# A change to a kernel

A Trainium2 kernel in raw Bass. Each change is traced through the code before it is run; then its result is given, and at the end why.

## The inputs

From the reference program:

~~~python
kernel_name = 'mk_decoder_postln_d2_seqx_r8_8e0897'
~~~

The reference program's inputs, by name, type and shape:

~~~text
x: float32 [4, 256, 256]
ctx_512: float32 [4, 512, 64]
L0_attn_Wq: float32 [256, 256]
L0_attn_Wk: float32 [256, 256]
L0_attn_Wv: float32 [256, 256]
L0_attn_Wo: float32 [256, 256]
L0_xattn_Wq: float32 [2048, 256]
L0_xattn_w_kc_q: float32 [16, 128, 192]
L0_xattn_w_kc_kv: float32 [16, 128, 64]
L0_xattn_W_qr: float32 [16, 192, 64]
L0_xattn_W_kr: float32 [16, 64, 64]
L0_xattn_Wo: float32 [256, 2048]
L0_ffn_gate_w: float32 [8, 256]
L0_ffn_w13: float32 [8, 512, 256]
L0_ffn_w2: float32 [8, 256, 256]
L0_ffn_sw1: float32 [256, 256]
L0_ffn_sw2: float32 [256, 256]
L0_ffn_sw3: float32 [256, 256]
L0_ffn_expert_bias: float32 [8]
L1_attn_w_qkv: float32 [768, 256]
L1_attn_q_norm_w: float32 [256]
L1_attn_k_norm_w: float32 [256]
L1_attn_w_o: float32 [256, 256]
L1_xattn_Wq: float32 [2048, 256]
L1_xattn_w_kc_q: float32 [16, 128, 192]
L1_xattn_w_kc_kv: float32 [16, 128, 64]
L1_xattn_W_qr: float32 [16, 192, 64]
L1_xattn_W_kr: float32 [16, 64, 64]
L1_xattn_Wo: float32 [256, 2048]
L1_ffn_gate_w: float32 [32, 256]
L1_ffn_Wg: float32 [32, 256, 96]
L1_ffn_Wu: float32 [32, 256, 96]
L1_ffn_Wd: float32 [32, 96, 256]
L1_ffn_cWg: float32 [16, 256, 128]
L1_ffn_cWu: float32 [16, 256, 128]
L1_ffn_cWd: float32 [16, 128, 256]
~~~

## The kernel

This version passes the check below. Parts that the changes do not touch are left out, as marked.

~~~python
from contextlib import ExitStack
import numpy as np
import concourse.bass as bass
from concourse import mybir
F32 = mybir.dt.float32
F32R = mybir.dt.float32r
BF16 = mybir.dt.bfloat16
I32 = mybir.dt.int32
U32 = mybir.dt.uint32
ALU = mybir.AluOpType
ACT = mybir.ActivationFunctionType
AX = mybir.AxisListType
P = 128
B, S, D = 4, 256, 256
NT = B * S // P
DC = D // P
# ... lines 17 to 21 left out
E0, HID = 8, 256
# ... lines 23 to 35 left out
def program(nc, a, out):
    ctx = ExitStack()
    with ctx:
        rounded_buffers = {}
        def rat(kb, n):
            if (kb, n) not in rounded_buffers:
                with nc.sbuf_tensor(f"below_rounded{len(rounded_buffers)}", [P, int(kb * 256)], F32), \
                        nc.sbuf_tensor(f"rounded_at_{int(kb * 1024)}_{n}", [P, n], F32R) as t:
                    rounded_buffers[kb, n] = t[:, :]
            return rounded_buffers[kb, n]
        with nc.sbuf_tensor("mem", [P, 53120], F32) as mem:
            pass
        pp = [ctx.enter_context(nc.psum_tensor(f"ps{i}", [P, 1024], F32)) for i in range(4)]
        ps = [pp[i // 2][:, i % 2 * 512:(i % 2 + 1) * 512] for i in range(8)]
        def sem(name):
            return ctx.enter_context(nc.semaphore(name))
        def at(kb, n, dt=F32, pattern=None, **k):
            words = n if dt != BF16 else n // 2
            v = mem[:, int(kb * 256):int(kb * 256) + words]
            v = v if dt == F32 else v.bitcast(dt)
            return v.rearrange(pattern, **k) if pattern else v
        XW = at(0, NT * ROW, pattern="p (t d) -> p t d", t=NT)
        X = XW[:, :, 0:D]
        XT = at(8.5, DC * B * S, pattern="p (c s) -> p c s", c=DC)
        ident = at(204, P)
        identb = at(204.5, P, BF16)
        small = at(17, 7 * 256)
        KV = at(24, B * KC * 2 * DK, pattern="p (n c d) -> p n c d", c=2, d=DK)
        KH, KL = ([rat(kb + 2 * b, L) for b in range(B)] for kb in (32, 192))
        QS = [rat(40 + 2 * h, B * S // 2) for h in range(H)]
        PW = at(72, NPAIR * D, pattern="p (g n) -> p g n", g=NPAIR)
        PR = [at(kb, L) for kb in (80, 82, 84, 86, 200, 202)]
        SB = [[1, 2, 7], [0, 1, 2, 7]]
        CT = [at(kb, NPAIR * B * S, pattern="p (g s) -> p g s", g=NPAIR) for kb in (136, 136)]
# ... lines 70 to 105 left out
        q_a, q_c, q_d = sem("q_exponents"), sem("q_rounded"), sem("q_clipped")
        declare("sw", "route", "a1w", "a1tab", "a1n", "x1proj", "x1fold", "x1q", "x1tab")
        f_log, f_sig, f_hot = sem("f_logits"), sem("f_scores"), sem("f_onehots")
        f_wt, f_wt_ev = sem("f_wT_psum"), sem("f_wT_ready")
# ... lines 110 to 116 stand in the diff
        a1_pad, a1_vpad, a1_tev_d = sem("a1_padding"), sem("a1_value_padding"), sem("a1_kT_ready")
        a1_vh, a1_mb, a1_rc, a1_t = sem("a1_values_ready"), sem("a1_mask_ready"), sem("a1_recip"), sem("a1_probsT")
        a1_ca, a1_cd, a1_pv = sem("a1_probsT_act"), sem("a1_probsT_dve"), sem("a1_pv")
        a1_nm, a1_ao = sem("a1_normed"), sem("a1_out_ready")
# ... lines 121 to 160 left out
        NW8, EARLY8 = 24, 8
# ... lines 162 to 164 left out
        late8 = [at(kb, 512, BF16) for kb in [120 + i for i in range(16)]]
        rawa, expa, rnda = [at(152, 512), at(154, 512)], [at(156, 512), at(158, 512)], [at(82, 512, BF16), at(83, 512, BF16)]
        w13T = at(104, DC * E0 * 2 * HID, BF16, "p (c n) -> p c n", c=DC)
        w2T = at(120, 2 * E0 * D, BF16, "p (c n) -> p c n", c=2)
        mrow = at(40, 2 * E0 * B * S, BF16, "p (m s) -> p m s", m=2 * E0)
        q8 = at(72, 2 * NT * D, BF16, "p (s t d) -> p s t d", s=4, t=4)
        qT8 = at(94, 2 * DC * B * S, BF16, "p (s c t) -> p s c t", s=4, c=DC)
        shT = at(86, 2 * B * S, pattern="p (m s) -> p m s", m=2)
        QM = [at(160 + 16 * i, E0 * DC * 512, BF16, "p (e c s) -> p e c s", e=E0, c=DC) for i in range(2)]
        HM = [at(kb, E0 * DC * 512, BF16, "p (e c s) -> p e c s", e=E0, c=DC) for kb in (136, 160, 176, 104)]
# ... lines 175 to 181 stand in the diff
        blkP = [col(16) for _ in range(2)]
        limita = [col(3 * 16).rearrange("p (v b) -> p v b", v=3) for _ in range(2)]
        limitw = [ps[0][:, 48 * i:48 * i + 48].rearrange("p (v b) -> p v b", v=3) for i in range(2)]
        limit_of = col(3)
        score0, choice0 = (col(NT * E0).rearrange("p (t e) -> p t e", e=E0) for _ in range(2))
# ... lines 187 to 189 left out
        hot0 = col(2 * NT * E0).rearrange("p (j t e) -> p j t e", j=2, t=NT)
        hot0b = col(NT * E0).bitcast(BF16).rearrange("p (j t e) -> p j t e", j=2, t=NT)
        prod0 = col(2 * NT * E0).rearrange("p (j t e) -> p j t e", j=2, t=NT)
# ... lines 193 to 195 left out
        wo1 = [at(kb, 2 * D, pattern="p (c n) -> p c n", c=2) for kb in (134, 202)]
# ... lines 197 to 200 left out
        qS, kS = ([at(kb + 4 * b, 4 * S, pattern="p (c s) -> p c s", c=4) for b in range(B)] for kb in (40, 56))
# ... lines 202 to 204 left out
        qh, ra = [at(kb, 512) for kb in (120, 122)], at(124, 512)
        pr1 = [at(120 + 2 * i, 512) for i in range(6)]
        PT1 = [at(kb, 512) for kb in (132, 136, 138, 140)]
# ... lines 208 to 243 left out
        sg1, ab1 = (at(kb, 2 * 256, pattern="p (i n) -> p i n", i=2) for kb in (35, 37))
# ... lines 245 to 249 left out
        lg1, score1, rw1, rank1 = (at(kb, NT * E1, pattern="p (t e) -> p t e", e=E1) for kb in (47, 48, 49, 60))
        hot1, prod1 = (at(kb, NT * K1 * E1, pattern="p (t j e) -> p t j e", j=K1, e=E1) for kb in (50, 54))
# ... lines 252 to 257 left out
        counts, tiles_of, start_of, end_of, shift_of = (at(61 + 0.125 * i, 1) for i in range(5))
        from_start, from_end, inside = (at(62 + 0.25 * i, 64) for i in range(3))
        table = at(63, 4 * 64, pattern="p (k i) -> p k i", k=4)
# ... lines 261 to 266 stand in the diff
                return copy(T1a[:, k::2, :], src[:, :].rearrange("p (h d) -> p h d", d=DK))
            if k < 4:
                return copy(T1b[0:64, k - 2::2, :], src[0:64, :].rearrange("p (h d) -> p h d", d=DK))
# ... lines 270 to 280 left out
        def _(sp):
            def blocks_of(v):
                return v.rearrange("(k p) d -> p k d", p=P)
            load(sp, "xT", XT, a["xT"])
# ... lines 285 to 300 left out
            for k in range(NW8):
# ... lines 302 to 306 left out
                if k == EARLY8:
                    sp.wait_ge(ld["route"], 80)
                    sp.dma_start(blocks_of(sums[0])[:, NT:NT + 1, :], empty_row[:, 0:D].unsqueeze(1)).then_inc(s_fill, 16)
                    sp.dma_start(blocks_of(sums[1]), empty_row[:, 0:D].unsqueeze(1).to_broadcast([P, NT + 1, D])).then_inc(s_fill, 16)
                sp.dma_start(raww[k % 3], a["f0_w"][:, k, :]).then_inc(raw_ld[k % 3], 16)
                if k >= EARLY8:
                    b0, b1 = 17 * (k - EARLY8), min(17 * (k - EARLY8) + 17, DUMMY + 1)
                    sp.dma_start(blocks_of(slots)[:, b0:b1, :], empty_row.unsqueeze(1).to_broadcast([P, b1 - b0, ROW])).then_inc(s_fill, 16)
            sp.wait_ge(o_ready, 2 * NT)
            load(sp, "sw", sw1T, a["f0_sw1"])
            load(sp, "sw", sw3T, a["f0_sw3"])
            load(sp, "sw", sw2T, a["f0_sw2"])
            load(sp, "a1n", nw1, a["a1_norm"])
            sp.wait_ge(f_wt_ev, NW8 // 2)
            sp.wait_ge(f_wt, NW8 // 2)
            sp.wait_ge(f_up, 4)
# ... lines 323 to 368 left out
        def _(pe):
            def output_and_layernorm(n, product, router=None):
# ... lines 371 to 379 left out
                def logits(t):
                    dst, gate, done, per = router
# ... lines 382 to 384 left out
                    for c in range(DC):
                        mm = pe.matmul(dst(t), XT[:, c, t * P:(t + 1) * P], gate[:, c, :],
                                       start=c == 0, stop=c == DC - 1)
                    if (t + 1) % per == 0:
                        mm.then_inc(done, 1)
# ... lines 390 to 528 left out
            def fold_outputs(bank, kckv, wo):
                for g in range(NPAIR // 2):
                    dst = bank()
# ... lines 532 to 537 left out
            def queries_layer0(half):
# ... lines 539 to 541 left out
                for p in range(NPAIR):
# ... lines 543 to 547 left out
                    for c in range(DC):
                        mm = pe.matmul(ps[SB[0][k % 3]][:, :], NW[:, c, p * P:(p + 1) * P],
                                       XT[:, c, half * 512:(half + 1) * 512], start=c == 0, stop=c == DC - 1)
# ... lines 551 to 597 left out
            def cross_attention_out(lay):
                def product(t, bank):
                    pe.wait_ge(x_ctx, UNITS // 4 * lay + (NPAIR if t < 2 else UNITS // 4))
                    for p in range(NPAIR):
                        mm = pe.matmul(bank, CT[lay][:, p, t * P:(t + 1) * P], PW[:, p, :], start=p == 0, stop=p == NPAIR - 1)
                    return mm
                return product
            def weights_turned(f, bank, parts, copied):
                pe.wait_ge(q_d, 2 * f + 2)
                pe.wait_ge(f_wt_ev, copied)
                dst = bank[:, :].bitcast(BF16).rearrange("p (c n) -> p c n", c=DC)
                for kk in range(2):
                    for r in range(2):
                        for c in range(DC):
                            o = kk * 256 + r * P
                            mm = pe.transpose(dst[:, c, o:o + P], parts[kk][:, r * 256 + c * P:r * 256 + (c + 1) * P], identb)
                mm.then_inc(f_wt, 1)
            def early_weights(f):
                weights_turned(f, ps[1 if f < 3 else 3], [rndw[(2 * f + kk) % 4] for kk in range(2)], f)
            def experts_layer0():
                pe.wait_ge(xT_ready, 2 * NT)
                pe.wait_ge(q_d, NW8)
# ... lines 620 to 631 stand in the diff
                    mm.then_inc(f_mr, 1)
                def token_transposes(s):
                    pe.wait_ge(q_d, NW8 + 2 * s + 2)
                    if s >= 2:
                        pe.wait_ge(f_qt_ev, s - 1)
                    dst = ps[6 + s % 2][:, :].bitcast(BF16).rearrange("p (c t) -> p c t", c=DC)
                    for t in range(4):
# ... lines 639 to 692 stand in the diff
                    for e in range(E0):
                        for c in range(2):
                            mm = pe.matmul(bank, HM[2 * (t // 4) + j][:, e, c, (t % 4) * P:(t % 4 + 1) * P],
                                           w2T[:, c, e * D:(e + 1) * D], start=False, stop=j == c == 1 and e == E0 - 1)
                return mm
            def window_attention():
# ... lines 699 to 709 left out
                for t in range(NT):
# ... lines 711 to 714 left out
                    for c in range(DC):
                        pe.matmul(ps[2 * (t % 2)][:, :], XT[:, c, t * P:(t + 1) * P], wqkv[:, c, 0:512],
                                  start=c == 0, stop=c == DC - 1)
                    for c in range(DC):
                        mm = pe.matmul(ps[2 * (t % 2) + 1][:, 0:D], XT[:, c, t * P:(t + 1) * P], wqkv[:, c, 512:768],
# ... lines 720 to 729 left out
                for m in range(PAIRS1 + 3):
                    if m < PAIRS1:
# ... lines 732 to 740 left out
                        for hh in [0] * (KEEP_FIRST if m < 3 else KEEP) + [0, 1]:
                            pe.matmul(ps[2 * (m % 2) + hh], identb, mask.unsqueeze(1).to_broadcast([P, g, 512 // g]), start=True, stop=False,
# ... lines 743 to 780 left out
            def window_attention_out(t, bank):
                pe.wait_ge(a1_ao, 12 * (t // 2) + (12 if t % 2 else 4))
                for c in range(4):
                    mm = pe.matmul(bank, aT1[:, c, t * P:(t + 1) * P], wo1[c // 2][:, c % 2, :], start=c == 0, stop=c == 3)
                return mm
            def fold_layer1():
                f = [FOLDS0]
                def bank():
# ... lines 789 to 794 left out
                fold_outputs(bank, kckv_1, wo_1)
                pe.wait_ge(ld["x1fold"], 32)
                for g in range(NPAIR // 2):
                    for v in range(2):
                        dst, r = bank(), slice(64 * v, 64 * v + 64)
# ... lines 800 to 811 left out
                for h in range(H):
                    dst = bank()
# ... lines 814 to 948 left out
        def _(dve):
            def step(ins):
                link(dve, dve_step, "dve", ins)
            def output_and_layernorm(n):
                def normalise(t):
                    g = NT * n + t
                    dve.wait_ge(rstd_ready, g + 1)
                    dve.tensor_scalar(X[:, t, :], X[:, t, :], aggr[:, t, 0:1], rstd[:, t:t + 1],
                                      ALU.subtract, ALU.mult).then_inc(xn_ready, 1)
# ... lines 958 to 974 left out
            def channel_attention():
# ... lines 976 to 978 left out
                def neg_max(b):
# ... lines 980 to 982 left out
                    dve.tensor_scalar(a0nm[:, b, :], a0nm[:, b, :], SC0, None, ALU.mult).then_inc(a0_max, 1)
# ... lines 984 to 986 left out
                for b in range(B):
                    dve.wait_ge(a0_exp, b + 1)
                    step(dve.reciprocal(a0rec[:, b, :], a0sum[:, b, :]))
                    for m in range(DC):
                        last = dve.tensor_scalar(A0[b % 2][:, m, :], A0[b % 2][:, m, :], a0rec[:, b, m:m + 1], None, ALU.mult)
# ... lines 992 to 1003 left out
            def low_queries(k, bank):
                dve.wait_ge(x_qhi, k + 1)
                for hh in range(2):
                    r, o = slice(64 * hh, 64 * hh + 64), slice(64 - 64 * hh, 128 - 64 * hh)
                    q = QS[2 * (k % NPAIR) + hh]
                    last = dve.tensor_tensor(q[o, :], ps[bank][r, :], q[r, :].bitcast(F32), ALU.subtract)
                last.then_inc(x_qlo, 1)
            def cross_attention(lay, first, end):
                u0, g0 = UNITS * lay, UNITS // 4 * lay
                for i in range(first, end + 4):
# ... lines 1014 to 1032 left out
                    if lay == 0:
                        k, part = EARLY8 + i // 5, i % 5
                        if k < NW8 and part < 3:
                            exponents(k, raww[k % 3], part)
                        if EARLY8 < k <= NW8 and part >= 3:
# ... lines 1038 to 1040 left out
            def exponents(k, src, part=None):
                pw = blkP[k % 2]
                ex, limits = (expw[k % 2], limitw[k % 2]) if k < NW8 else (expa[k % 2], limita[k % 2])
                if part in (None, 0):
                    if k < NW8:
# ... lines 1046 to 1049 left out
                if part in (None, 1):
                    step(dve.tensor_reduce(pw, by_block(ex), AX.X, ALU.max))
                    step(dve.tensor_tensor(limits, pw.unsqueeze(1).to_broadcast([P, 3, 16]),
                                           limit_of.unsqueeze(2).to_broadcast([P, 3, 16]), ALU.mult))
                if part in (None, 2):
                    dve.scalar_tensor_tensor(by_block(ex), by_block(ex), 1.5 * 2.0 ** 20, per_block(limits[:, 2, :]),
                                             ALU.mult, ALU.max).then_inc(q_a, 1)
            def quantised(k, src, dst):
                ex, r, pw, limits = expa[k % 2], rnda[k % 2], blkP[k % 2], limita[k % 2]
                step(dve.tensor_scalar(ex.bitcast(I32), src.bitcast(I32), 0x7F800000, None, ALU.bitwise_and))
                step(dve.tensor_reduce(pw, by_block(ex), AX.X, ALU.max))
                step(dve.tensor_tensor(limits, pw.unsqueeze(1).to_broadcast([P, 3, 16]),
                                       limit_of.unsqueeze(2).to_broadcast([P, 3, 16]), ALU.mult))
                step(dve.scalar_tensor_tensor(by_block(ex), by_block(ex), 1.5 * 2.0 ** 20, per_block(limits[:, 2, :]),
                                              ALU.mult, ALU.max))
                step(dve.tensor_tensor(src, ex, src, ALU.add))
                step(dve.tensor_tensor(r, src, ex, ALU.subtract))
                step(dve.tensor_tensor(by_block(r), by_block(r), per_block(limits[:, 0, :]), ALU.min))
                dve.tensor_tensor(by_block(dst), by_block(r), per_block(limits[:, 1, :]), ALU.max).then_inc(q_d, 1)
            def per_block(v):
                return v.unsqueeze(2).to_broadcast([P, 16, BLK])
            def clipped(k, r, dst, part=None):
                limits = limitw[k % 2] if k < NW8 else limita[k % 2]
# ... lines 1073 to 1075 left out
                if part in (None, 1):
                    dve.tensor_tensor(by_block(dst), by_block(r), per_block(limits[:, 1, :]), ALU.max).then_inc(q_d, 1)
            def experts_layer0():
                dve.wait_ge(ld["route"], 80)
                dve.wait_ge(f_sig, 1)
                bias = bias0.unsqueeze(1).to_broadcast([P, NT, E0])
# ... lines 1082 to 1089 left out
                for j in range(2):
                    last = dve.tensor_tensor(hot0[:, j, :, :], iota[:, 0:E0].unsqueeze(1).to_broadcast([P, NT, E0]),
                                             pick0[:, :, j:j + 1].to_broadcast([P, NT, E0]), ALU.is_equal)
                step(last)
                dve.tensor_copy(hot0b.rearrange("p j t e -> p (j t e)"), hot0.rearrange("p j t e -> p (j t e)")).then_inc(f_hot, 1)
                for j in range(2):
                    last = dve.tensor_tensor(prod0[:, j, :, :], hot0[:, j, :, :], score0, ALU.mult)
                step(last)
                step(dve.tensor_reduce(top0, prod0, AX.X, ALU.add))
                step(dve.tensor_tensor(den0, top0[:, 0, :], top0[:, 1, :], ALU.add))
                step(dve.tensor_scalar(den0, den0, 1e-20, None, ALU.add))
                step(dve.reciprocal(den0, den0))
                step(dve.tensor_tensor(top0, top0, den0.unsqueeze(1).to_broadcast([P, 2, NT]), ALU.mult))
# ... lines 1103 to 1134 stand in the diff
                    j, t0 = s % 2, 4 * (s // 2) + 2 * (n % 2)
                    for t in range(2):
                        last = dve.tensor_scalar(rawa[k % 2][:, t * D:(t + 1) * D], X[:, t0 + t, :],
# ... lines 1138 to 1169 stand in the diff
                dve.tensor_copy(maskb, mask1).then_inc(a1_mb, 1)
                hf = HD1 // 2
                def turned(t):
                    dve.wait_ge(a1_tp, t + 1)
                    dve.tensor_copy(kS[t // 2][:, :, (t % 2) * P:(t % 2 + 1) * P],
                                    ps[5 + 2 * (t % 2)].rearrange("p (c s) -> p c s", c=4)).then_inc(a1_tev_d, 1)
                for t in range(NT + 2):
                    if t < NT:
                        dve.wait_ge(a1_rs, t + 1)
                        for a2 in range(2):
                            last = dve.scalar_tensor_tensor(qh[t % 2][:, a2 * D:(a2 + 1) * D], ps[2 * (t % 2)][:, a2 * D:(a2 + 1) * D],
                                                            rs1[:, t, a2:a2 + 1], nw1[:, a2, :], ALU.mult, ALU.mult)
# ... lines 1182 to 1185 left out
                        for lo, hi in ((0, hf), (hf, 0)):
                            last = dve.tensor_tensor(rot[:, :, lo:lo + hf], src[:, :, hi:hi + hf],
                                                     rope1[:, 1, t % 2:t % 2 + 1, lo:lo + hf].to_broadcast([P, 32, hf]), ALU.mult)
                        step(dve.tensor_tensor(ra.rearrange("p (h d) -> p h d", d=HD1), src,
                                               rope1[:, 0, t % 2:t % 2 + 1, :].to_broadcast([P, 32, HD1]), ALU.mult))
# ... lines 1191 to 1196 left out
                    if t >= 2:
                        turned(t - 2)
                for m in range(PAIRS1 + 4):
# ... lines 1200 to 1206 left out
                    if m < PAIRS1:
                        b, kind, i, g = window_pair(m)
                        dve.wait_ge(a1_s, m + 1)
                        dve.tensor_reduce(mx1[m % 4][:, 0:2 * g], pp[m % 2][:, :].rearrange("p (g w) -> p g w", g=2 * g),
# ... lines 1211 to 1239 left out
            def rotated_queries(half):
# ... lines 1241 to 1243 left out
                for k in range(half * NPAIR, (half + 1) * NPAIR):
                    if k >= 2:
                        dve.wait_ge(x_q2, k - 1)
                    for ch in range(3):
                        q = 3 * k + ch
                        dve.wait_ge(x_q1, q + 1)
                        bank = ps[SB[1][q % 4]]
                        for v in range(2):
                            if ch != 1:
                                last = dve.tensor_tensor(QR[k % 2][:, ch, v, :].rearrange("p (b s) -> p b s", b=2),
                                                         bank[:, :].rearrange("p (b s) -> p b s", b=2),
                                                         qtab[:, v, ch, :].unsqueeze(1).to_broadcast([P, 2, S]), ALU.mult)
                                continue
                            for hh in range(2):
                                r = slice(64 * hh, 64 * hh + 64)
                                last = dve.tensor_tensor(QR[k % 2][64 * v:64 * v + 64, 1, hh, :].rearrange("p (b s) -> p b s", b=2),
                                                         bank[r, :].rearrange("p (b s) -> p b s", b=2),
                                                         qtab[r, v, 1, :].unsqueeze(1).to_broadcast([64, 2, S]), ALU.mult)
# ... lines 1262 to 1265 left out
            def route_layer1(b):
                two = slice(2 * b, 2 * b + 2)
                wide = [P, 2, K1, E1]
# ... lines 1269 to 1271 left out
                dve.tensor_tensor(lg1[:, two, :], lg, red1[:, two].unsqueeze(2).to_broadcast([P, 2, E1]), ALU.subtract).then_inc(e_cent, 1)
# ... lines 1273 to 1280 left out
                step(dve.tensor_tensor(hot1[:, two, :, :], iota.unsqueeze(1).unsqueeze(1).to_broadcast(wide),
                                       XW[:, two, EX:EX + K1].unsqueeze(3).to_broadcast(wide), ALU.is_equal))
# ... lines 1283 to 1286 left out
                step(dve.tensor_tensor(prod1[:, two, :, :], hot1[:, two, :, :], rw1[:, two, :].unsqueeze(2).to_broadcast(wide), ALU.mult))
# ... lines 1288 to 1290 left out
                step(dve.tensor_tensor(XW[:, two, WT:WT + K1], XW[:, two, WT:WT + K1],
                                       den1[:, two].unsqueeze(2).to_broadcast([P, 2, K1]), ALU.mult))
                dve.wait_ge(e_rank, b + 1)
                step(dve.tensor_tensor(rank1[:, two, :], ps[RB[b]][:, 64:128].rearrange("p (t e) -> p t e", e=E1),
                                       region.unsqueeze(1).to_broadcast([P, 2, E1]), ALU.add))
                step(dve.tensor_tensor(prod1[:, two, :, :], hot1[:, two, :, :], rank1[:, two, :].unsqueeze(2).to_broadcast(wide), ALU.mult))
                step(dve.tensor_reduce(posf[:, two, :], prod1[:, two, :, :], AX.X, ALU.add))
                dve.tensor_copy(pos[:, two, :], posf[:, two, :]).then_inc(e_pos, 1)
            def tables_layer1():
# ... lines 1300 to 1313 left out
                dve.scalar_tensor_tensor(table[r, 3, :], iota_tile, shift_of[r, :], inside[r, :], ALU.add, ALU.mult).then_inc(e_rhs, 1)
# ... lines 1315 to 1318 left out
                dve.tensor_scalar(where[:, 2, :], ps[3][:, 192:256], float(P), float(DUMMY * P), ALU.mult, ALU.add).then_inc(e_tabs, 1)
            def experts_layer1():
# ... lines 1321 to 1327 left out
                def acts(i):
# ... lines 1329 to 1333 left out
                    dve.scalar_tensor_tensor(ab1[:, i % 2, I1:I1 + IC1], both[:, I1:I1 + IC1], 0.05, sg1[:, i % 2, I1:I1 + IC1],
                                             ALU.mult, ALU.mult).then_inc(e_a, 1)
# ... lines 1336 to 1341 left out
                def weighted(i):
# ... lines 1343 to 1346 left out
                    dve.tensor_scalar(y1[:, i % 4, :], ps[6 + i % 2][:, 0:D], wt1[:, i % 4:i % 4 + 1], None, ALU.mult).then_inc(e_y, 1)
# ... lines 1348 to 1355 left out
                def normalise(t):
                    dve.wait_ge(rstd_ready, 5 * NT + t + 1)
                    dve.tensor_scalar(X[:, t, :], X[:, t, :], aggr[:, t, 0:1], rstd[:, t:t + 1],
                                      ALU.subtract, ALU.mult).then_inc(xn_ready, 1)
# ... lines 1360 to 1382 left out
            experts_layer0()
# ... lines 1384 to 1397 left out
        def _(act):
            def fold_copied(k):
                act.wait_ge(fold_mm, k + 1)
                folded(k, lambda dst, src: act.activation(dst, src, ACT.Copy)).then_inc(fold_ev_0, 1)
            def output_and_layernorm(n):
                if n == SUBLAYERS - 1:
                    return
                for t in range(-2 if n == 0 else 0, NT):
# ... lines 1406 to 1414 left out
                    act.activation(XT[:, :, t * P:(t + 1) * P],
                                   ps[4 + t % 2][:, 0:D].rearrange("p (c s) -> p c s", c=DC), ACT.Copy)\
                       .then_inc(xT_ready, 1)
            def channel_attention():
                for t in range(NT):
                    act.wait_ge(a0_qk, t + 1)
                    act.activation(qk[:, t, :], ps[t % 2][:, :], ACT.Copy).then_inc(a0_qk_ev, 1)
# ... lines 1422 to 1431 left out
                for b in range(B):
# ... lines 1433 to 1435 left out
                    act.activation(oT0[:, :, b * S:(b + 1) * S],
                                   ps[2 + b % 2][:, :].rearrange("p (m s) -> p m s", m=DC), ACT.Copy).then_inc(a0_o_ev, 1)
            def high_queries(k, bank):
                for hh in range(2):
                    r = slice(64 * hh, 64 * hh + 64)
                    last = act.activation(QS[2 * (k % NPAIR) + hh][r, :], ps[bank][r, :], ACT.Copy)
                last.then_inc(x_qhi, 1)
            def cross_attention(lay, first, end):
                u0, g0 = UNITS * lay, UNITS // 4 * lay
                for i in range(first, end + 9):
# ... lines 1446 to 1454 left out
                    if i % 4 == 0 and first <= 4 * g:
                        b, p = g // NPAIR, g % NPAIR
                        act.wait_ge(x_pv, g0 + g + 1)
                        act.activation(CT[lay][:, p, b * S:(b + 1) * S], ps[5 + g % 2][:, 0:S], ACT.Copy).then_inc(x_ctx, 1)
                    j = i - 4
                    if first <= j < end and (lay == 0 or j % 2 == 0):
# ... lines 1461 to 1464 left out
                        act.activation(PT[g % 2][:, :, j % 2, (j // 2 % 2) * P:(j // 2 % 2 + 1) * P],
                                       ps[3 + j % 2][:, :].rearrange("p (k s) -> p k s", k=KC), ACT.Copy)\
# ... lines 1467 to 1473 left out
            def weights_copied(f, bank):
                act.wait_ge(f_wt, f + 1)
                dst = w13T[:, :, f * 512:(f + 1) * 512] if f < 8 else w2T[:, :, (f - 8) * 512:(f - 7) * 512]
                act.activation(dst, bank[:, :].bitcast(BF16).rearrange("p (c n) -> p c n", c=DC), ACT.Copy).then_inc(f_wt_ev, 1)
            def experts_layer0():
                act.wait_ge(f_log, 1)
# ... lines 1480 to 1518 stand in the diff
                        act.wait_ge(a1_qkv, t + 1)
                        for a2 in range(2):
                            last = act.activation(junk[:, a2 * D:(a2 + 1) * D], ps[2 * (t % 2)][:, a2 * D:(a2 + 1) * D], ACT.Square,
                                                  accum_out=ss1[:, t, a2:a2 + 1])
                        last.then_inc(a1_sq, 1)
                        act.activation(V1[t][:, :, 0, :], ps[2 * (t % 2) + 1][:, 0:D].rearrange("p (h d) -> p h d", d=HD1), ACT.Copy)\
# ... lines 1525 to 1527 left out
                    if j >= 0:
                        act.wait_ge(a1_tp, j + 1)
                        act.activation(qS[j // 2][:, :, (j % 2) * P:(j % 2 + 1) * P],
                                       ps[4 + 2 * (j % 2)].rearrange("p (c s) -> p c s", c=4), ACT.Copy).then_inc(a1_tev, 1)
                for m in range(PAIRS1 + 2):
                    j = m - 2
                    if 0 <= j < PAIRS1:
                        for hh in range(2):
                            if window_copy[j, hh][0] == "act":
# ... lines 1537 to 1539 left out
                                act.activation(PT1[(2 * j + hh) % 4], ps[4 + hh], ACT.Copy).then_inc(a1_ca, 1)
# ... lines 1541 to 1556 left out
            def experts_layer1():
# ... lines 1558 to 1564 left out
                def rows_turned(i):
# ... lines 1566 to 1568 left out
                    act.activation(xT1[:, i % 2, :, :], ps[i % 2][:, 0:D].rearrange("p (c s) -> p c s", c=DC), ACT.Copy).then_inc(e_xte, 1)
                rows_turned(0)
                for n in range(TILES):
# ... lines 1572 to 1576 left out
                    act.activation(sg1[:, n % 2, 0:I1 + IC1], ps[2 + n % 2][:, 0:I1 + IC1], ACT.Silu).then_inc(e_silu, 1)
# ... lines 1578 to 1584 left out
            experts_layer0()
# ... lines 1586 to 1594 left out
        def _(pool):
# ... lines 1596 to 1603 left out
            def rstd_of(g, t):
                pool.wait_ge(var_ready, g + 1)
                step(pool.tensor_scalar(vareps[:, t:t + 1], aggr[:, t, 1:2], 1.0, LN_EPS, ALU.mult, ALU.add))
                pool.tensor_tensor(rstd[:, t:t + 1], vareps[:, t:t + 1], mhalf, ALU.pow).then_inc(rstd_ready, 1)
            def rotate_context():
# ... lines 1609 to 1611 left out
                def table(i, d0, d1):
                    return kvtab[:, i:i + 1, :, d0:d1].to_broadcast([P, B, KC, d1 - d0])
                hf = DK // 2
                pool.tensor_tensor(by_batch(KV[:, :, 0, :], 0, DK), by_batch(kvraw, 0, DK), table(0, 0, DK), ALU.mult)
                pool.tensor_tensor(by_batch(kvtmp, 0, hf), by_batch(kvraw, hf, DK), table(1, 0, hf), ALU.mult)
                step(pool.tensor_tensor(by_batch(kvtmp, hf, DK), by_batch(kvraw, 0, hf), table(1, hf, DK), ALU.mult))
# ... lines 1618 to 1620 left out
            def cross_attention(lay):
                u0 = UNITS * lay
                for i in range(UNITS):
                    pool.wait_ge(x_rec, u0 + i + 1)
                    pool.tensor_scalar(PR[i % 6], PR[i % 6], rinv[:, i % 8:i % 8 + 1], 1.0, ALU.mult, ALU.mult)\
                        .then_inc(x_nrm, 1)
                    k, part = EARLY8 + i // 5, i % 5
                    if lay == 0 and k < NW8 and part >= 3:
                        rounded(k, raww[k % 3], expw[k % 2], rndw[k % 4], part - 3)
            def rounded(k, src, ex, r, part=None):
# ... lines 1631 to 1633 left out
                if part in (None, 1):
                    if 4 <= k < EARLY8 + 4:
                        pool.wait_ge(f_wt, min((k - 4) // 2 + 1, EARLY8 // 2))
                    elif k >= 2:
# ... lines 1638 to 1643 stand in the diff
                    last = pool.memset(QK1[i][:, :, HD1:32], 0.0)
                last.then_inc(a1_pad, 1)
                for t in range(NT):
                    pool.wait_ge(a1_sq, t + 1)
                    pool.tensor_scalar(sse1[:, t, 0:1], ss1[:, t, 0:1], HD1 / D, RMS_EPS * HD1, ALU.mult, ALU.add)
                    step(pool.tensor_scalar(sse1[:, t, 1:2], ss1[:, t, 1:2], 1.0 / D, RMS_EPS, ALU.mult, ALU.add))
                    pool.tensor_tensor(rs1[:, t, :], sse1[:, t, :], mhalf2, ALU.pow).then_inc(a1_rs, 1)
                pool.memset(V1pad, 0.0).then_inc(a1_vpad, 1)
                for m in range(PAIRS1):
                    g = window_pair(m)[3]
                    pool.wait_ge(a1_rc, m + 1)
                    for hh in range(2):
                        v = pr1[(2 * m + hh) % 6].rearrange("p (g w) -> p g w", g=g)
                        pool.tensor_tensor(v, v, rc1[m % 4][:, g * hh:g * hh + g].unsqueeze(2).to_broadcast([P, g, 512 // g]), ALU.mult)\
                            .then_inc(a1_nm, 1)
            def experts_layer1():
                pool.wait_ge(s_fill, 16 * (NW8 - EARLY8 + 2))
# ... lines 1661 to 1678 left out
            pool.tensor_copy(identb, ident).then_inc(s_identb, 1)
            rotate_context()
            for k in range(4):
                rounded(k, raww[k % 3], expw[k % 2], rndw[k % 4])
# ... lines 1683 to 1688 stand in the diff
            cross_attention(1)
            output_and_layernorm(4)
            experts_layer1()
            output_and_layernorm(5)
def layouts(i):
# ... lines 1694 to 1760 left out
    turned = np.concatenate([s[hf:], -s[:hf]])
    o["x1_tab"] = np.ascontiguousarray(np.stack([np.tile(c.T, (2, 1)), np.tile(turned, (2, 1))])
# ... lines 1763 to 1801 left out
~~~

## The check

Each version is built for the chip and then run in the instruction-level simulator with its race detector on. The run must end, and the outputs must be finite and agree with the reference within bounds. A version can fail by a data race, a semaphore race, a deadlock, NaN or inf, wrong values, a read of memory that it has not written, or a refusal by the build. The simulator fills memory that was never written with NaN and refuses most reads of bytes that still belong to an earlier tile. The race detector takes semaphore waits and drains, with what follows from them, as order. Queue order serves between TensorE's matmuls and transposes, except in the row-tile case below; on another engine it does not order a compute instruction's write after an earlier compute instruction's read, whatever the distance. It also counts as data races, when nothing orders them, two engines on one PSUM bank and 32-partition quadrant, reads included; two matmuls from different row tiles of one tiling mode into one bank and quadrant; and two Pool instructions in which different Q7 cores both read or both write the same 16 partitions, the cores being counted from each operand's start partition. A wait on an engine's compute instruction covers its earlier compute instructions. Most reads of SBUF or PSUM bytes last written under another tensor's name are refused, padding included.

## Change 1, to the kernel above

~~~diff
--- before.py
+++ after.py
@@ -110,7 +110,7 @@
         f_up, f_silu, f_sh = sem("f_shared_psum"), sem("f_shared_silu"), sem("f_shared_ready")
         f_mr, f_mr_ev, f_qt, f_qt_ev = sem("f_mask_psum"), sem("f_mask_ready"), sem("f_tokT_psum"), sem("f_tokT_ready")
         f_qm, f_h, f_hs, f_hh = sem("f_masked_ready"), sem("f_hidden_psum"), sem("f_hidden_silu"), sem("f_hidden_ready")
-        f_ht, f_ht_ev, f_hm = sem("f_hidT_psum"), sem("f_hidT_ready"), sem("f_hid_masked")
+        f_ht, f_diag, f_hm = sem("f_hidT_psum"), sem("f_diagonals"), sem("f_hid_masked")
         a1_qkv, a1_sq, a1_rs = sem("a1_qkv"), sem("a1_squares"), sem("a1_rms")
         a1_qh, a1_qp, a1_tp, a1_tev = sem("a1_scaled"), sem("a1_rotated"), sem("a1_qkT"), sem("a1_qkT_ready")
         a1_s, a1_mx, a1_ex = sem("a1_scores"), sem("a1_neg_max"), sem("a1_probs")
@@ -175,7 +175,9 @@
         sw2T = at(192, 2 * D, pattern="p (c n) -> p c n", c=2)
         sw1T = at(200, DC * HID, pattern="p (c n) -> p c n", c=DC)
         sw3T = at(202, DC * HID, pattern="p (c n) -> p c n", c=DC)
-        sg0 = [at(194, 512), at(196, 512)]
+        sg0 = [at(kb, 512) for kb in (176, 178, 102, 102)]
+        SHARED = [0, 2, 4, 4]
+        hid0 = [at(kb, 512) for kb in (80, 84, 94, 96, 98, 100, 152, 154)]
         sh0 = [at(194 + i, D) for i in range(4)]
         gate0, gate1 = col(DC * E0).rearrange("p (c e) -> p c e", c=DC), col(DC * E1).rearrange("p (c e) -> p c e", c=DC)
         iota, bias0 = col(E1), col(E0)
@@ -261,6 +263,8 @@
         R = [at(kb, NT * D, pattern="p (t d) -> p t d", t=NT) for kb in (48, 56)]
         RB = [6, 7, 0, 1]
         block = ctx.enter_context(nc.Block())
+        def hidden_pair(q):
+            return pp[3 if q % 2 else 2 if q < 16 else 0]
         def folded(k, copy):
             src = ps[6 + k % 2]
             if k < 2:
@@ -620,12 +624,15 @@
                 for f in range(EARLY8 // 2, NW8 // 2):
                     weights_turned(f, ps[4 + f % 2], late8[2 * f - EARLY8:2 * f - EARLY8 + 2], f - 1)
                 pe.wait_ge(f_hot, 1)
-                for f in range(4 * E0):
-                    j, e, h = f // (2 * E0), f // 2 % E0, f % 2
+                def mask_rows(f):
+                    s, e = f // E0, f % E0
+                    j, h = s % 2, s // 2
                     if f < 2:
                         pe.wait_ge(f_wt_ev, NW8 // 2)
                     if f >= 2:
                         pe.wait_ge(f_mr_ev, f - 1)
+                    if f == 3 * E0:
+                        pe.wait_ge(f_sh, 3)
                     for t in range(4):
                         hot = hot0b[:, j, 4 * h + t, e:e + 1].to_broadcast([P, P])
                         mm = pe.matmul(ps[4 + f % 2][:, t * P:(t + 1) * P], hot, identb, start=True, stop=True)
@@ -639,54 +646,77 @@
                         for c in range(DC):
                             mm = pe.transpose(dst[:, c, t * P:(t + 1) * P], q8[:, s, t, c * P:(c + 1) * P], identb)
                     mm.then_inc(f_qt, 1)
+                def shared(k):
+                    m, h = k // 2, k % 2
+                    if k == 2:
+                        pe.wait_ge(f_mr_ev, 3 * E0)
+                    if k == 3:
+                        pe.wait_ge(f_mr_ev, 4 * E0)
+                    for w, o in ((sw1T, 0), (sw3T, 1)):
+                        for c in range(DC):
+                            mm = pe.matmul(ps[SHARED[k] + o][:, :], w[:, c, m * P:(m + 1) * P],
+                                           XT[:, c, h * 512:(h + 1) * 512], start=c == 0, stop=c == DC - 1)
+                    mm.then_inc(f_up, 1)
+                for f in range(E0):
+                    mask_rows(f)
                 pe.wait_ge(ld["sw"], 48)
                 pe.wait_ge(f_sig, 1)
-                for k in range(4):
-                    if k % 2 == 0:
-                        token_transposes(k // 2)
-                    m, h = k // 2, k % 2
-                    if k >= 2:
-                        pe.wait_ge(f_sh, k - 1)
-                    for w, o in ((sw1T, 0), (sw3T, 1)):
+                shared(0)
+                shared(1)
+                for f in range(E0, 2 * E0):
+                    mask_rows(f)
+                token_transposes(0)
+                for f in range(2 * E0, 3 * E0):
+                    mask_rows(f)
+                pe.wait_ge(f_sh, 2)
+                for w in range(16):
+                    s, t = w // 4, w % 4
+                    if w >= 4:
+                        pe.wait_ge(f_hh, w - 3)
+                    for e in range(E0):
+                        if t == 0 and e % 4 == 0:
+                            pe.wait_ge(f_qm, 2 * s + 1 + e // 4)
                         for c in range(DC):
-                            mm = pe.matmul(ps[2 * (k % 2) + o][:, :], w[:, c, m * P:(m + 1) * P],
-                                           XT[:, c, h * 512:(h + 1) * 512], start=c == 0, stop=c == DC - 1)
-                    mm.then_inc(f_up, 1)
-                def hidden_transposes(s):
-                    pe.wait_ge(q_d, NW8 + 8 + 2 * s + 2)
-                    if s == 0:
-                        pe.wait_ge(f_qt_ev, 4)
-                    if s >= 2:
-                        pe.wait_ge(f_ht_ev, s - 1)
-                    dst = ps[6 + s % 2][:, :].bitcast(BF16).rearrange("p (c t) -> p c t", c=DC)
-                    for t in range(4):
-                        for c in range(2):
-                            mm = pe.transpose(dst[:, c, t * P:(t + 1) * P], q8[:, s, t, c * P:(c + 1) * P], identb)
-                    mm.then_inc(f_ht, 1)
-                for s in range(4):
-                    if s == 0:
-                        token_transposes(2)
-                        token_transposes(3)
-                    pe.wait_ge(f_qm, s + 1)
-                    for t in range(4):
-                        w = 4 * s + t
-                        if w == 0:
-                            pe.wait_ge(f_sh, 4)
-                        if w >= 4:
-                            pe.wait_ge(f_hh, w - 3)
-                        for e in range(E0):
-                            for c in range(DC):
-                                mm = pe.matmul(ps[w % 4][:, :], QM[s % 2][:, e, c, t * P:(t + 1) * P],
-                                               w13T[:, c, e * 512:(e + 1) * 512], start=e == c == 0,
-                                               stop=e == E0 - 1 and c == DC - 1)
-                        mm.then_inc(f_h, 1)
-                    if s >= 1:
-                        hidden_transposes(s - 1)
-                hidden_transposes(3)
+                            mm = pe.matmul(ps[w % 4][:, :], QM[s % 2][:, e, c, t * P:(t + 1) * P],
+                                           w13T[:, c, e * 512:(e + 1) * 512], start=e == c == 0,
+                                           stop=e == E0 - 1 and c == DC - 1)
+                    mm.then_inc(f_h, 1)
+                    if w in (1, 6, 9):
+                        token_transposes(w // 4 + 1)
+                    if w in (3, 11):
+                        shared(2 + w // 8)
+                    if 5 <= w < 9:
+                        mask_rows(3 * E0 + 2 * (w - 5))
+                        mask_rows(3 * E0 + 2 * (w - 5) + 1)
+                    if w in (13, 14):
+                        hidden_turned(0, 2 * (w - 13))
+                hidden_turned(1, 0)
+                hidden_turned(1, 2)
+            def hidden_turned(s, t0):
+                j, h = s % 2, s // 2
+                pe.wait_ge(q_d, NW8 + 8 + 2 * s + t0 // 2 + 1)
+                pe.wait_ge(f_diag, 4 * s + t0 + 2)
+                if s == t0 == 0:
+                    pe.wait_ge(f_sh, 4)
+                if s == 2 and t0 == 0:
+                    pe.wait_ge(f_hh, 16)
+                for t in (t0, t0 + 1):
+                    for c in range(2):
+                        q = 8 * s + 2 * t + c
+                        if q >= 2:
+                            pe.wait_ge(f_hm, q - 1)
+                        for e in range(0, E0, 4):
+                            mm = pe.matmul(hidden_pair(q)[:, e * P:(e + 4) * P].rearrange("p (e s) -> p e s", e=4),
+                                           q8[:, s, t, c * P:(c + 1) * P],
+                                           mrow[:, j * E0 + e:j * E0 + e + 4, h * 512 + t * P:h * 512 + (t + 1) * P],
+                                           start=True, stop=True)
+                        mm.then_inc(f_ht, 1)
             def experts_layer0_out(t, bank):
-                pe.wait_ge(f_hm, 2 * (t // 4) + 2)
                 if t == 0:
-                    pe.wait_ge(f_sh, 4)
+                    pe.wait_ge(f_hh, 16)
+                if 1 <= t <= 4:
+                    hidden_turned(2 + (t - 1) // 2, 2 * ((t - 1) % 2))
+                pe.wait_ge(f_hm, 16 * (t // 4) + 8 + 2 * (t % 4) + 2)
                 for c in range(2):
                     pe.matmul(bank, shT[:, c, t * P:(t + 1) * P], sw2T[:, c, :], start=c == 0, stop=False)
                 for j in range(2):
@@ -1103,32 +1133,25 @@
                 def shared(k):
                     m, h = k // 2, k % 2
                     dve.wait_ge(f_silu, k + 1)
-                    dve.tensor_tensor(shT[:, m, h * 512:(h + 1) * 512], ps[2 * (k % 2) + 1][:, :], sg0[k % 2], ALU.mult)\
+                    dve.tensor_tensor(shT[:, m, h * 512:(h + 1) * 512], ps[SHARED[k] + 1][:, :], sg0[k], ALU.mult)\
                        .then_inc(f_sh, 1)
                 def piece(n):
                     return q8[:, n // 2, 2 * (n % 2):2 * (n % 2) + 2, :].rearrange("p t d -> p (t d)")
                 def masked(s):
                     j, h = s % 2, s // 2
                     dve.wait_ge(f_qt_ev, s + 1)
-                    if s == 0:
-                        dve.wait_ge(f_mr_ev, 4 * E0)
+                    dve.wait_ge(f_mr_ev, E0 * (s + 1))
                     if s >= 2:
                         dve.wait_ge(f_h, 4 * (s - 1))
-                    for e in range(E0):
-                        for c in range(DC):
-                            last = dve.tensor_tensor(QM[s % 2][:, e, c, :], qT8[:, s, c, :],
-                                                     mrow[:, j * E0 + e, h * 512:(h + 1) * 512], ALU.mult)
-                    last.then_inc(f_qm, 1)
-                def hidden_masked(s):
-                    j, h = s % 2, s // 2
-                    dve.wait_ge(f_ht_ev, s + 1)
-                    if s:
-                        dve.wait_ge(f_h, 16 if s >= 2 else 12)
-                    for e in range(E0):
-                        for c in range(DC):
-                            last = dve.tensor_tensor(HM[s][:, e, c, :], qT8[:, s, c, :],
-                                                     mrow[:, j * E0 + e, h * 512:(h + 1) * 512], ALU.mult)
-                    last.then_inc(f_hm, 1)
+                    wide = [P, 4, DC, 512]
+                    for e in range(0, E0, 4):
+                        dve.tensor_tensor(QM[s % 2][:, e:e + 4, :, :], qT8[:, s, :, :].unsqueeze(1).to_broadcast(wide),
+                                          mrow[:, j * E0 + e:j * E0 + e + 4, h * 512:(h + 1) * 512].unsqueeze(2).to_broadcast(wide),
+                                          ALU.mult).then_inc(f_qm, 1)
+                def hidden(w):
+                    dve.wait_ge(f_hs, w + 1)
+                    dve.tensor_tensor(hid0[w // 2][:, (w % 2) * D:(w % 2 + 1) * D], ps[w % 4][:, D:2 * D], sh0[w % 4],
+                                      ALU.mult).then_inc(f_hh, 1)
                 for n in range(8):
                     k = NW8 + n
                     s = n // 2
@@ -1138,32 +1161,32 @@
                                                  top0[:, j, t0 + t:t0 + t + 1], None, ALU.mult)
                     step(last)
                     quantised(k, rawa[k % 2], piece(n))
-                    if n == 4:
-                        masked(0)
-                    if n == 5:
+                    if n == 2:
                         shared(0)
                         shared(1)
+                        masked(0)
+                    if n == 4:
+                        for w in range(3):
+                            hidden(w)
+                        masked(1)
+                        hidden(3)
+                        shared(2)
+                    if n == 6:
+                        hidden(4)
+                        hidden(5)
+                        masked(2)
                     if n == 7:
-                        shared(2)
+                        hidden(6)
+                        hidden(7)
+                        masked(3)
+                for b in range(8):
+                    if b < 4:
+                        hidden(2 * b + 8)
+                        hidden(2 * b + 9)
+                    if b == 1:
                         shared(3)
-                        masked(1)
-                dve.wait_ge(f_qt, 4)
-                for w in range(16):
-                    k = NW8 + 8 + w // 2
-                    dve.wait_ge(f_hs, w + 1)
-                    dve.tensor_tensor(rawa[k % 2][:, (w % 2) * D:(w % 2 + 1) * D], ps[w % 4][:, D:2 * D], sh0[w % 4],
-                                      ALU.mult).then_inc(f_hh, 1)
-                    if w % 2 == 1:
-                        dve.wait_ge(f_hh, w + 1)
-                        quantised(k, rawa[k % 2], piece(w // 2))
-                    if w in (4, 8):
-                        masked(w // 4 + 1)
-                    if w == 10:
-                        hidden_masked(0)
-                    if w == 14:
-                        hidden_masked(1)
-                for s in range(2, 4):
-                    hidden_masked(s)
+                    dve.wait_ge(f_hh, 2 * b + 2)
+                    quantised(NW8 + 8 + b, hid0[b], piece(b))
             def window_attention():
                 dve.wait_ge(ld["a1n"], 16)
                 dve.wait_ge(ld["a1tab"], 32)
@@ -1480,39 +1503,57 @@
                 act.activation(score0.rearrange("p t e -> p (t e)"), ps[0][:, 0:NT * E0], ACT.Sigmoid).then_inc(f_sig, 1)
                 for f in range(EARLY8 // 2, NW8 // 2):
                     weights_copied(f, ps[4 + f % 2])
-                for f in range(4 * E0):
+                def mask_rows(f):
+                    s, e = f // E0, f % E0
+                    j, h = s % 2, s // 2
                     act.wait_ge(f_mr, f + 1)
-                    act.activation(mrow[:, f // 2, (f % 2) * 512:(f % 2 + 1) * 512], ps[4 + f % 2][:, :], ACT.Copy)\
-                       .then_inc(f_mr_ev, 1)
-                def turned(s, done, bank, ev):
-                    act.wait_ge(done, s + 1)
-                    act.activation(qT8[:, s, :, :], ps[bank + s % 2][:, :].bitcast(BF16).rearrange("p (c t) -> p c t", c=DC),
-                                   ACT.Copy).then_inc(ev, 1)
-                for k in range(4):
-                    if k % 2:
-                        act.wait_ge(f_up, k + 1)
-                    if k >= 2:
-                        act.wait_ge(f_sh, k - 1)
-                    if k % 2 == 0:
-                        turned(k // 2, f_qt, 6, f_qt_ev)
-                        act.wait_ge(f_up, k + 1)
-                    act.activation(sg0[k % 2], ps[2 * (k % 2)][:, :], ACT.Silu).then_inc(f_silu, 1)
+                    act.activation(mrow[:, j * E0 + e, h * 512:(h + 1) * 512], ps[4 + f % 2][:, :], ACT.Copy).then_inc(f_mr_ev, 1)
+                def turned(s):
+                    act.wait_ge(f_qt, s + 1)
+                    act.activation(qT8[:, s, :, :], ps[6 + s % 2][:, :].bitcast(BF16).rearrange("p (c t) -> p c t", c=DC),
+                                   ACT.Copy).then_inc(f_qt_ev, 1)
+                def shared(k):
+                    act.wait_ge(f_up, k + 1)
+                    if k == 3:
+                        act.wait_ge(f_sh, 3)
+                    act.activation(sg0[k], ps[SHARED[k]][:, :], ACT.Silu).then_inc(f_silu, 1)
+                def hidden_turned(s, t0):
+                    for t in (t0, t0 + 1):
+                        for c in range(2):
+                            q = 8 * s + 2 * t + c
+                            if q == 8:
+                                act.wait_ge(f_h, 12)
+                            if q == 16:
+                                act.wait_ge(f_h, 16)
+                            act.wait_ge(f_ht, q + 1)
+                            act.activation(HM[s][:, :, c, t * P:(t + 1) * P], hidden_pair(q).rearrange("p (e s) -> p e s", e=E0),
+                                           ACT.Copy).then_inc(f_hm, 1)
+                for f in range(E0):
+                    mask_rows(f)
+                shared(0)
+                shared(1)
+                for f in range(E0, 2 * E0):
+                    mask_rows(f)
+                turned(0)
+                for f in range(2 * E0, 3 * E0):
+                    mask_rows(f)
                 for w in range(16):
-                    if w == 0:
-                        turned(2, f_qt, 6, f_qt_ev)
-                        turned(3, f_qt, 6, f_qt_ev)
                     act.wait_ge(f_h, w + 1)
-                    if w == 0:
-                        act.wait_ge(f_sh, 4)
                     if w >= 4:
                         act.wait_ge(f_hh, w - 3)
                     act.activation(sh0[w % 4], ps[w % 4][:, 0:D], ACT.Silu).then_inc(f_hs, 1)
-                    if w >= 8 and w % 4 == 0:
-                        s = w // 4 - 2
-                        act.wait_ge(f_qm, s + 1)
-                        turned(s, f_ht, 6, f_ht_ev)
-                for s in (2, 3):
-                    turned(s, f_ht, 6, f_ht_ev)
+                    if w in (1, 6, 9):
+                        turned(w // 4 + 1)
+                    if w in (3, 11):
+                        shared(2 + w // 8)
+                    if 5 <= w < 9:
+                        mask_rows(3 * E0 + 2 * (w - 5))
+                        mask_rows(3 * E0 + 2 * (w - 5) + 1)
+                    if w in (13, 14):
+                        hidden_turned(0, 2 * (w - 13))
+                for s in range(1, 4):
+                    hidden_turned(s, 0)
+                    hidden_turned(s, 2)
             def window_attention():
                 for t in range(NT + 2):
                     if t < NT:
@@ -1638,6 +1679,16 @@
                         pool.wait_ge(q_d, k - 1)
                     pool.tensor_tensor(r, src, ex, ALU.subtract).then_inc(q_c, 1)
                     pool.wait_ge(q_c, k + 1)
+            def experts_layer0():
+                pool.wait_ge(f_hot, 1)
+                for s in range(4):
+                    j, h = s % 2, s // 2
+                    pool.wait_ge(f_qm, 2 * s + 2)
+                    for t in range(4):
+                        wide = [P, E0, P]
+                        pool.tensor_tensor(mrow[:, j * E0:(j + 1) * E0, h * 512 + t * P:h * 512 + (t + 1) * P],
+                                           identb.unsqueeze(1).to_broadcast(wide),
+                                           hot0b[:, j, 4 * h + t, :].unsqueeze(2).to_broadcast(wide), ALU.mult).then_inc(f_diag, 1)
             def window_attention():
                 pool.wait_ge(o_ready, 3 * NT)
                 for i in range(2):
@@ -1683,6 +1734,7 @@
             output_and_layernorm(0)
             cross_attention(0)
             output_and_layernorm(1)
+            experts_layer0()
             output_and_layernorm(2)
             window_attention()
             output_and_layernorm(3)
~~~

### Trace

1. The hunks, in order.
   - Semaphore `f_ht_ev` becomes `f_diag`.
   - `sg0` gets four entries at 176, 178, 102, 102 KiB. `SHARED = [0, 2, 4, 4]` and `hid0` (eight 2 KiB buffers at 80, 84, 94 to 100, 152, 154) are new.
   - `hidden_pair(q)` picks `pp[2]`, `pp[3]` or `pp[0]`.
   - PE: mask rows are reordered by (s, e), the shared products are spread out, and the hidden transposes become matmuls against diagonals in `mrow`, partly inside `experts_layer0_out`.
   - DVE: `masked` becomes two 4-D operations with two `f_qm` increments. `hidden(w)` writes `hid0`, and `hidden_masked` goes.
   - ACT: same new order, with `hidden_turned` copying `pp` pairs to `HM`.
   - Pool: `experts_layer0` rewrites `mrow` with diagonals and counts `f_diag`.

2. Meaning of the diagonal product. The stationary operand is `q8[:, s, t, c*P:(c+1)*P]` (tokens × hid) and the moving operand is `identb * hot` (tokens × e, s). The output is hid × (e, token) = q·hot, which is the masked transpose. N is 4·128 = 512 fp32, one bank per matmul, and e = 0, 4 fill the two banks of a pair. The values agree with the old `HM`.

3. Mask row order. `mask_rows(f)` has s = f // 8, j = s % 2, h = s // 2. At f = 8, s = 1, j = 1, h = 0; ACT writes `mrow[:, 8, 0:512]`. At f = 24, s = 3 gives j = 1, h = 1. PE and ACT use the same banks 4 + f % 2, and PE waits for `f_mr_ev >= f-1`. `masked(s)` waits for `E0*(s+1)`, which covers slice s.

4. Pool rewrites slice (j, h) after `f_qm >= 2s+2`, once both halves of `masked(s)` have read it. ACT's writes precede `masked(s)` through `f_mr_ev`, so DVE's `f_qm` carries that order. Its inputs are `identb` (made by Pool under `s_identb`) and `hot0b` (after `f_hot`). The eight cores each stay in their own partitions. Broadcast bf16 operands have three free dimensions at most. PE's diagonal read waits for `f_diag >= 4s+t0+2`; for s = 0, t0 = 0 that is 2, so tiles 0 and 1 are written. For s = 3, t0 = 2 it is 16, the total.

5. DVE operand shape. `wide = [P, 4, DC, 512]` has three free dimensions beside the partition. `qT8[:, s].unsqueeze(1)` steps 0 over e; `mrow.unsqueeze(2)` steps 0 over c. These are 4-D patterns, and the Trainium skill (SBUF page) describes operands as 4-D tensors with partitions carried apart. The output `QM[:, e:e+4]` merges contiguously. On the s3s3d3 layout for `tensor_tensor`, the passing `prod1` product with `wide = [P, 2, K1, E1]` has the same rank, with three free dimensions.

6. Space of the new buffers. `w13T` is at 104: DC·8·512 = 8192 bf16, 16 KiB, to 120. `w2T` is 4096 bf16, 8 KiB, 120 to 128. `mrow` is 16·1024 bf16, 32 KiB, 40 to 72. `q8` is 2·8·256 = 4096 bf16 as dims s 4, t 4, d 256, 8 KiB, 72 to 80. `shT` is at 86 to 94. `qT8` is 2·2·1024 = 4096 bf16, 8 KiB, 94 to 102. `sg0[2]` and `sg0[3]` take 102 to 104 and fit. `hid0[0]` 80 to 82 and `hid0[1]` 84 to 86 are free of `rnda` (82 to 84).

7. Does `hid0` at 94 to 102 overwrite `qT8`? Each `qT8[s]` is 2 KiB: s = 0 at 94, 1 at 96, 2 at 98, 3 at 100. `hid0[2]` (w = 4, 5) is written at n == 6, after `masked(0)`, its reader on DVE at n == 2. `hid0[3]` (w = 6, 7) overwrites slice 1 at n == 7, after `masked(1)` at n == 4. `hid0[4]` (w = 8, 9) at b = 0 and `hid0[5]` at b = 1 follow `masked(2)`, `masked(3)`. The reads precede the writes on DVE with `step` waits in `quantised` between them; `f_qm` itself need not be waited on when later `step` waits cover earlier instructions. For `hid0[5]` after `masked(3)`: `masked(3)` at n == 7 is followed by `hidden(8)`, `hidden(9)`, then `wait_ge(f_hh, 2)` and `quantised(b=0)` with its steps before `hidden(10)`. `hid0[4]` at 98 overwrites slice 2, whose reader `masked(2)` precedes `quantised` of n = 7. Both close.

8. `hid0[6]`, `hid0[7]` at 152, 154 are `rawa`. `hidden(12)` runs at b = 2, after all n quantisations: closed by steps. `HM[0]` at 136: 8·2·512 bf16 = 16 KiB, 136 to 152, clear of `rawa`. `HM[1]` is 160 to 176 (`QM[0]`), `HM[2]` 176 to 192 (`QM[1]`), `HM[3]` 104 to 120 (`w13T`).

9. ACT writes `HM[1]` from q = 8 after `f_h >= 12`: `QM[0]` was last read by s = 2, windows 8 to 11, so closed. `HM[2]` from q = 16 waits for `f_h >= 16`, closing `QM[1]` and `w13T`. The old `late8` buffers at 120 to 136 are untouched by `HM[0]`.

10. `sg0[0]`, `sg0[1]` lie at 176 and 178 inside `QM[1]`. DVE reads them in `shared(0)`, `shared(1)` at n == 2; `masked(1)` writes `QM[1]` at n == 4 after quantisations. ACT's write precedes through `f_silu`. ACT's first write at 176 comes after the cross-attention users of that range, which are left out; ACT reaches it after `f_up`, whose PE products follow `XT` ready. `sg0[3]` waits for `f_sh >= 3`.

11. `sh0` at 194 to 198 (D words, 1 KiB each) no longer meets `sg0`. `sw2T` is 192 to 194. Fine.

12. PSUM banks. `shared(0)`, `shared(1)` use 0 to 3; `w = 0` waits for `f_sh >= 2`. `shared(2)` after w = 3 uses banks 4, 5 with `f_mr_ev >= 24`. `mask_rows(24)` waits for `f_sh >= 3`. `shared(3)` after w = 11 waits for `f_mr_ev >= 32`. `hidden_turned(0, 0)` writes `pp[2]`, waiting for `f_sh >= 4`.
   q = 1 uses `pp[3]`, banks 6 and 7, last read by ACT's `turned(2)` at w = 6 and `turned(3)` at w = 9. Does PE wait for that? PE waits for `f_diag`, but only 2. It also waits for `q_d`, and before w = 13 it waits for `f_qm >= 7` at w = 12. `masked(3)` waits for `f_qt_ev >= 4`, so the chain closes. `token_transposes(3)` at w = 9 waits for `f_qt_ev >= 2`; `token_transposes(2)` waits for 1.

13. `hidden_pair(q)` for q >= 16 even is `pp[0]`, banks 0 and 1. `f_hh >= 16` closes those for s = 2. At t = 0 of the output, though, bank use continues: `bank` in `output_and_layernorm` is left out. `experts_layer0_out(0)` comes before `hidden_turned(2, 0)` at t = 1. The output bank must avoid 0, 1, 6, 7; the LN transposes on ACT use 4 and 5. Banks 2 and 3 remain for the outputs, and the wait `f_hh >= 16` at t == 0 fits that choice. LN transposes into 4, 5 start after q = 14, whose copy is covered by `f_hm >= 10` only at t = 0.

14. Could transposes of LN tile 0 meet `pp[2]` while q = 14 is uncopied? `hidden_turned(2, 0)` at t = 1 waits for `f_hm >= 15` at q = 16 and 16 at q = 17. The transpose of tile 0 follows later product calls on PE, and the ACT copies are earlier than ACT's LN work.

15. Deadlock trial. ACT at w = 3: `shared(2)` waits for `f_up >= 3`. PE after w = 3 issues it; ACT's silu precedes DVE `shared(2)`. DVE at n == 4 runs hidden(0..2), `masked(1)`, `hidden(3)`, `shared(2)`. `masked(1)` needs `f_qt_ev >= 2`, given by ACT after w = 1, and PE's `token_transposes(1)` after w = 1 needs `q_d` of n = 3. PE w = 4 needs `f_hh >= 1` and `f_qm >= 3`. Good.
   DVE n == 6: `hidden(4)`, `hidden(5)`, then `masked(2)` needs `f_qt_ev >= 3`: transposes after w = 6, with w = 6 needing `f_hh >= 3`. It needs `f_mr_ev >= 24` and `f_h >= 4`. PE w = 6 precedes its transposes, which need `q_d` of n = 5. ACT reaches w = 6 after `mask_rows` 24, 25, which need `f_sh >= 3`, given at n == 4. Good.
   n == 7: `hidden(6)`, `hidden(7)`, `masked(3)` needs `f_qt_ev >= 4`, after w = 9, and `f_h >= 8`. PE w = 8 needs `f_hh >= 5`, `f_qm >= 5`; w = 9 needs 6. `f_mr_ev` 32 comes from ACT w = 8. ACT at w = 9 needs `f_hh >= 6`. Good.
   b = 1: `hidden(10)`, `hidden(11)`, `shared(3)` after w = 11, which needs `f_hh >= 8`. PE w = 12 needs `f_hh >= 9`. `hidden_turned(0, 0)` after w = 13 needs b = 0's `q_d` and `f_sh >= 4`. (0, 2) after w = 14 needs b = 1; w = 14 needs `f_hh >= 11`. `hidden_turned(1, 0)` follows w = 15, needing `f_hh >= 12`. No cycle.

16. Pool order. `output_and_layernorm(1)`, then `experts_layer0`, then `output_and_layernorm(2)`. All `f_diag` are given before LN 2, and none depends on it. `quantised` indices run from NW8 to NW8+15, as before.

17. Forecast. The riskiest access is PE's write of `pp[3]` at q = 1 over banks that ACT's `turned(2)` and `turned(3)` read, closed by `f_qm >= 7` through `masked(3)` and `f_qt_ev >= 4`. The left-out output banks remain the main uncertainty. A pass is expected.

Verdict before the run: it passes the check (chance of passing: 71 in 100).

### Result

The version passed the check. It also gave the right result on a Trainium2 chip.

## Why change 1 passed

A near version read memory that it had not written, or went out of bounds:

~~~text
RuntimeError: Attempt to read data for sbuf tensor rounded_at_32768_512 (id: 8) accessed memory that's potentially conflicting with
  - mem (line 46, 
~~~

From that version to this one:

~~~diff
--- before.py
+++ after.py
@@ -178,5 +178,5 @@
         sg0 = [at(kb, 512) for kb in (176, 178, 102, 102)]
         SHARED = [0, 2, 4, 4]
-        hid0 = [at(kb, 512) for kb in (80, 84, 32, 34, 36, 38, 152, 154)]
+        hid0 = [at(kb, 512) for kb in (80, 84, 94, 96, 98, 100, 152, 154)]
         sh0 = [at(194 + i, D) for i in range(4)]
         gate0, gate1 = col(DC * E0).rearrange("p (c e) -> p c e", c=DC), col(DC * E1).rearrange("p (c e) -> p c e", c=DC)
~~~

The easiest place to break is where `hid0` lives. Its entries at 94, 96, 98 and 100 are exactly the four 2 KiB slices of `qT8`, all named `mem`. The old hidden transposes refilled `qT8`; now nothing does, so each slice is dead after `masked(s)`. The order in the DVE code keeps that true. `masked(0)` stands at `n == 2` and `hidden(4)` at `n == 6`; `masked(1)` at `n == 4` and `hidden(6)` at `n == 7`. `masked(2)` stands at `n == 6` and `hidden(8)` at `b == 0`; `masked(3)` at `n == 7` and `hidden(10)` at `b == 1`. A `quantised` with its `step` waits lies between each pair.

The near version put these four buffers at 32 to 38, where `KH` holds its rounded tensors `rat(kb + 2 * b, L)`. Its message names `rounded_at_32768_512`, the one at 32 KiB, in conflict with `mem`. The deciding rule is the checker's: most reads of bytes last written under another tensor's name are refused. The reader is likely the second layer's cross-attention, whose lines are left out; the hidden values would then also have replaced the keys, so more than a name was wrong.

`q8` is rewritten by `piece(b)` after the removed `dve.wait_ge(f_qt, 4)`; `masked(3)`, waiting for `f_qt_ev` at 4, now gives that order.

The trace in hindsight. The forecast was right. Step 7 decided it: it paired each `qT8` slice with its last reader and the `quantised` steps before the overwrite. It did not raise tensor names, though 94 to 102 is all `mem`. Step 13 is false in "whose copy is covered by `f_hm >= 10` only at t = 0": 10 covers copies up to q = 9; the copy of q = 14 needs `f_hm` at 15, which step 14 has at q = 16. The rewrite of `q8` after the removed `f_qt` wait was never examined. Steps 10 and 13 rested on left-out lines, the second guessing the output banks; the pass settles both doubts for the simulator, and the chip result was right too.

To carry over. When a change moves a scratch buffer, check that the new bytes are dead for every later reader, in later layers too, and that no other tensor name still claims them.
